# A change to a kernel

A Trainium2 kernel in raw Bass. Each change is traced through the code before it is run; then its result is given, and at the end why.

## The inputs

From the reference program:

~~~python
kernel_name = 'mk_xattn_ffn_d4_seqx_r8_d3de52'
~~~

The reference program's inputs, by name, type and shape:

~~~text
x: float32 [8, 128, 512]
ctx_4096: float32 [8, 128, 512]
pos_BxS2: int32 [8, 128]
mask_Bx1x4096_ff1: float32 [8, 1, 512]
mask_BxSxS2_ik0: int32 [8, 128, 128]
L0_xattn_Wq: float32 [64, 128]
L0_xattn_bq: float32 [64]
L0_xattn_Wk: float32 [64, 128]
L0_xattn_bk: float32 [64]
L0_xattn_Wv: float32 [64, 128]
L0_xattn_bv: float32 [64]
L0_xattn_Wo: float32 [128, 64]
L0_xattn_bo: float32 [128]
L0_ffn_A: float32 [8, 16, 512]
L0_ffn_B: float32 [8, 512, 16]
L0_ffn_Wr: float32 [8, 512]
L0_ffn_br: float32 [8]
L1_xattn_conv_w: float32 [1, 2, 7]
L1_xattn_bn_gamma: float32 [1]
L1_xattn_bn_beta: float32 [1]
L1_ffn_W_base: float32 [512, 512]
L1_ffn_b_base: float32 [512]
L1_ffn_W_router: float32 [8, 512]
L1_ffn_lora_A: float32 [8, 16, 512]
L1_ffn_lora_B: float32 [8, 512, 16]
L2_xattn_Wq: float32 [512, 512]
L2_xattn_Wk: float32 [512, 128]
L2_xattn_Wv: float32 [512, 128]
L2_xattn_Wo: float32 [512, 512]
L2_ffn_W_gate: float32 [1376, 512]
L2_ffn_W_up: float32 [1376, 512]
L2_ffn_W_down: float32 [512, 1376]
L3_xattn_Wq: float32 [512, 4096]
L3_xattn_Wk: float32 [512, 1024]
L3_xattn_Wv: float32 [512, 1024]
L3_xattn_Wo: float32 [4096, 512]
L3_ffn_up: float32 [16, 32, 128]
L3_ffn_down: float32 [16, 128, 32]
L3_ffn_perm: int32 [512]
~~~

## The kernel

This version passes the check below. Parts that the changes do not touch are left out, as marked.

~~~python
from contextlib import ExitStack
import concourse.bass as bass
from concourse import mybir
from concourse.alu_op_type import AluOpType as ALU
import numpy as np
F32 = mybir.dt.float32
F32R = mybir.dt.float32r
BF16 = mybir.dt.bfloat16
I32 = mybir.dt.int32
ACT = mybir.ActivationFunctionType
AX = mybir.AxisListType
P = 128
B = 8
D = 512
KT = D // P
TOK = B * P
HALF = TOK // 2
F2 = 1376
FT = [P] * (F2 // P) + [F2 % P]
FGROUPS = [range(0, 4), range(4, 8), range(8, 11)]
RING, STAGE = 10, 5
N_CRUCIAL = 76
N_REST = P - N_CRUCIAL
ROUNDS = 7
DUMMY, TAKEN = 3.0e38, -3.4028234663852886e38
BIG = 1.0e9
EPS = 1e-5
U_L0F = 0
U_L1F = U_L0F + 2
U_L2X = U_L1F + 6
U_L2F = U_L2X + 19
U_L3X = U_L2F + 3 * len(FT)
U_L3F = U_L3X + 80
N_UNITS = U_L3F + 2
C_RA, C_RM, C_EXT, C_ONE = range(4)
C_IOTA = 4
N_CON = C_IOTA + KT
# ... lines 38 to 41 left out
def constants():
    p = np.arange(P)
    con = np.zeros((P, N_CON), np.float32)
    hi = p % 2 == 0
    con[:, C_RA], con[:, C_RM] = np.where(hi, 1, -1), np.where(hi, 0, 1)
    con[:, C_EXT] = p + 192
    con[:, C_ONE] = p % 32 == 24
    for k in range(KT):
        con[:, C_IOTA + k] = p + P * k
    t = np.arange(512, dtype=np.float32)[:, None]
    inv = (1.0 / np.float32(10000.0) ** (np.arange(0, P, 2, dtype=np.float32) / np.float32(P))).astype(np.float32)
    ang = np.concatenate([t * inv, t * inv], 1).astype(np.float32)
    sin = np.sin(ang)
    sin[:, :64] *= -1
    tabs = np.stack([np.cos(ang), sin]).astype(np.float32).reshape(2, KT, P, P)
    rep = np.zeros((P, 8, P), np.float32)
    e = np.arange(8)
    for i in range(4):
        which, half = i // 2, i % 2
        for h in range(4):
            row = 64 * which + 8 * (4 * half + h)
            for part, places in enumerate((((0, 16), (8,)), ((0, 8), (16,)))[which]):
                for at in places:
                    rep[row + e, 2 * i + part, 32 * h + at + e] = 1
    r = np.arange(32) % 16
    pick4 = np.zeros((32, 4, P), np.float32)
    block4 = np.zeros((32, 4, P), np.float32)
    pick4[np.arange(32), r // 4] = -1
    block4[np.arange(32), r % 4] = 1
    place = np.zeros((B, B, P), np.float32)
    for b in range(B):
        place[b, b, 24::32] = 1
    rep = np.concatenate([rep.reshape(P, 8 * P), np.zeros((P, 8 * P), np.float32)], 1)
    rep[:32, 8 * P:8 * P + 512] = pick4.reshape(32, 512)
    return {"rep": rep, "block4": block4, "place": place, "con": con, "ident": np.eye(P, dtype=np.float32), "tabs": tabs,
            "iota": np.broadcast_to(np.arange(512, dtype=np.float32), (P, 512)).copy()}
def lay_out(i):
    c = np.ascontiguousarray
    def tiles(w):
        return w.reshape(KT, P, -1).transpose(1, 0, 2).reshape(P, -1)
    def lora(a):
        return a.reshape(P, -1)
    units = [tiles(lora(i["L0_ffn_A"]).T), i["L0_ffn_B"].transpose(0, 2, 1).reshape(P, D)]
# ... lines 85 to 87 left out
    wq = i["L2_xattn_Wq"].reshape(D, 2, 4, 4, 16).transpose(0, 1, 3, 2, 4)
    wq = np.repeat(wq[:, :, :, :, None], 2, 4).reshape(D, 2, 4, P)
    wo = i["L2_xattn_Wo"].reshape(2, 4, 4, 16, D).transpose(0, 2, 1, 3, 4)
    wo = np.concatenate([wo, np.zeros_like(wo)], 3).reshape(2, 4, P, D)
    wk = np.repeat(i["L2_xattn_Wk"].reshape(D, 2, 4, 1, 16), 2, 3).reshape(D, 2, P)
    for s in range(2):
        q = [tiles(wq[:, s, r]) for r in range(4)]
        units += q + [tiles(wk[:, s]), tiles(i["L2_xattn_Wv"])] if s == 0 else [tiles(wk[:, s])] + q
        units += [wo[s, r] for r in range(4)]
# ... lines 97 to 130 left out
X_BEFORE = [B * n for n in (0, 1, 2, 3, 4, 6, 9, 17)]
# ... lines 132 to 135 left out
XD_CX = B * 4
XD_L2X = B * 4
XD_L2F = B * 6
XD_L3X = B * 9
XD_L3F = B * 17
XD_END = B * 18
# ... lines 142 to 145 left out
LN_L2X = (4, 2)
LN_L2F = (5, 3)
# ... lines 148 to 150 left out
    def __init__(self, step):
        self.step, self.next = step, 0
    def upto(self, n):
        while self.next < min(n, N_UNITS):
            self.step(self.next)
            self.next += 1
def program(nc, d, out):
    with ExitStack() as ctx:
        def sem(name):
            return ctx.enter_context(nc.semaphore(name))
        def sb(name, shape, dt=F32, where=ctx):
            return where.enter_context(nc.sbuf_tensor(name, shape, dt))
        bank = [ctx.enter_context(nc.psum_tensor(f"bank{i}", [P, 512], F32)) for i in range(8)]
        X = sb("X", [P, B, D])
# ... lines 165 to 167 left out
        probs = sb("probs", [P, 3, 512])
        probsT = sb("probsT", [P, 3, 512])
        nbias = sb("nbias", [P, 4, 4])
        psums = sb("psums", [P, 4, 4])
        rsums = sb("rsums", [P, 4, 4])
        xn = sb("xn", [P, 4, D])
        ident = sb("ident", [P, P])
        con = sb("con", [P, N_CON])
# ... lines 176 to 237 left out
        er = ExitStack()
        tabs = sb("tabs", [P, 2, KT, P], F32, er)
        pos_i = sb("pos_i", [P, TOK], I32, er)
        hot = sb("hot", [P, KT, TOK], F32, er)
# ... lines 242 to 251 left out
        ef.close()
# ... lines 253 to 265 left out
        er.close()
        eA.close()
        eB = ExitStack()
        xTh_b = sb("xTh_b", [P, KT, TOK], F32R, eB)
        xTl_b = sb("xTl_b", [P, KT, TOK], F32R, eB)
        cx = ExitStack()
        cTh = sb("cTh", [P, KT, TOK], F32R, cx)
        cTl = sb("cTl", [P, KT, TOK], F32R, cx)
        e2 = ExitStack()
        q2 = sb("q2", [P, 4, TOK], F32, e2)
        k2 = sb("k2", [P, TOK], F32, e2)
        v2 = sb("v2", [P, B, 8, 32], F32, e2)
        onT_h = sb("onT_h", [P, 2, 512], F32R, e2)
        onT_l = sb("onT_l", [P, 2, 512], F32R, e2)
# ... lines 280 to 286 left out
        e3 = ExitStack()
# ... lines 288 to 295 left out
        e3.close()
# ... lines 297 to 310 left out
        ctx_n = stage[:, 3:5, :]
# ... lines 312 to 315 left out
        def f32(ap):
            return ap.bitcast(F32)
# ... lines 318 to 333 left out
        v_chain = sem("v_chain")
        p_chain = sem("p_chain")
        ln_st, ln_mv, ln_rstd, ln_xn, ln_t, ln_hi, ln_lo = [sem(f"ln_{n}") for n in ("st", "mv", "rstd", "xn", "t", "hi", "lo")]
        ln_ve = sem("ln_ve")
        x_done = sem("x_done")
        chains = {}
        def link(eng, chain, ins):
            chains[chain.name] = chains.get(chain.name, 0) + 1
            ins.then_inc(chain, 1)
            eng.wait_ge(chain, chains[chain.name])
        owed = [0]
        def mm3(out_ap, wh, wl, mh, ml, start, stop):
            ins = nc.tensor.matmul(out_ap, wh, mh, start=start, stop=False)
            if owed[0]:
                ins.then_inc(w_used, owed[0])
                owed[0] = 0
            nc.tensor.matmul(out_ap, wh, ml, start=False, stop=False)
            return nc.tensor.matmul(out_ap, wl, mh, start=False, stop=stop)
        def place_of(u):
            return (u + 8) % RING
        def slot(u):
            return ring_h[:, place_of(u), :], ring_l[:, place_of(u), :]
        def col(k, parts=slice(None)):
            return con[parts, k:k + 1]
        def ln_step(v, n_ln, b):
            if 1 <= b <= B:
                if X_BEFORE[n_ln]:
                    v.wait_ge(x_done, X_BEFORE[n_ln] - B + b)
                nc.vector.bn_stats(stats[:, b - 1, :], X[:, b - 1, :]).then_inc(ln_st, 1)
            if b >= 2:
                v.wait_ge(ln_st, B * n_ln + b - 1)
                nc.vector.bn_aggr(mv[:, b - 2, :], stats[:, b - 2, :]).then_inc(ln_mv, 1)
        def ln_pool(g, n_ln):
            for b in range(B + 1):
                if b < B:
                    g.wait_ge(ln_mv, B * n_ln + b + 1)
                    nc.gpsimd.tensor_scalar(vare[:, b:b + 1], mv[:, b, 1:2], EPS, 1.0, ALU.add, ALU.mult).then_inc(ln_ve, 1)
                if b >= 1:
                    g.wait_ge(ln_ve, B * n_ln + b)
                    nc.gpsimd.tensor_tensor(rstd[:, b - 1:b], vare[:, b - 1:b], mhalf[:, b - 1:b], ALU.pow).then_inc(ln_rstd, 1)
# ... lines 374 to 377 left out
        def by_tile(ap):
            return ap.rearrange("p (k t) -> p k t", k=KT)
        def ln_dve(v, n_ln, n, th, tl):
            def low_half(b):
                v.wait_ge(ln_hi, B * n + b + 1)
                cut = slice(b * P, (b + 1) * P)
                nc.vector.tensor_tensor(tl[:, :, cut], by_tile(bank[6 + b % 2][:]),
                                        f32(th[:, :, cut]), ALU.subtract).then_inc(ln_lo, 1)
            for b in range(B):
                if b >= 4:
                    v.wait_ge(ln_t, B * n + b - 3)
                ln_norm(v, n_ln, b, xn[:, b % 4, :]).then_inc(ln_xn, 1)
                if b >= 2:
                    low_half(b - 2)
            low_half(B - 2)
            low_half(B - 1)
        def ln_pe(t, n):
            for b in range(B):
                t.wait_ge(ln_xn, B * n + b + 1)
                if b >= 2:
                    t.wait_ge(ln_lo, B * n + b - 1)
                for k in range(KT):
                    ins = nc.tensor.transpose(bank[6 + b % 2][:, k * P:(k + 1) * P],
                                              xn[:, b % 4, k * P:(k + 1) * P], ident[:, :])
                ins.then_inc(ln_t, 1)
        def ln_act(a, n, th):
            for b in range(B):
                a.wait_ge(ln_t, B * n + b + 1)
                nc.scalar.activation(th[:, :, b * P:(b + 1) * P], by_tile(bank[6 + b % 2][:]),
                                     ACT.Copy).then_inc(ln_hi, 1)
# ... lines 408 to 460 left out
        f_tl = sem("f_tl")
        f_y = sem("f_y")
        def router_act(a, i):
            a.wait_ge(f_mx, i + 1)
            nc.scalar.activation(sc[:, 0, :, :], lg[:, :, 0:8], ACT.Exp).then_inc(f_e, 1)
            for j in range(2):
                a.wait_ge(f_t, 2 * i + j + 1)
                nc.scalar.activation(lowT_h[:, j * 512:(j + 1) * 512], bank[4 + j][:], ACT.Copy).then_inc(f_th, 1)
# ... lines 469 to 568 left out
        c_lo = sem("c_lo")
        def chunk(k):
            return (probs, probsT)[k % 2][:, 0:2, :].rearrange("p a f -> p (a f)")
        a2_pj = sem("a2_pj")
        a2_pf = sem("a2_pf")
        a2_one = sem("a2_one")
        a2_s = sem("a2_s")
        a2_mx = sem("a2_mx")
        a2_e = sem("a2_e")
        a2_t = sem("a2_t")
        a2_pt = sem("a2_pt")
        a2_pv = sem("a2_pv")
        a2_rc = sem("a2_rc")
        a2_pn = sem("a2_pn")
        a2_oh = sem("a2_oh")
        a2_ol = sem("a2_ol")
        a2_y = sem("a2_y")
        def pj2(s, j):
            return 12 + j if s else (j - 2) % 12 if j < 10 and j >= 2 else 8 + (j if j < 2 else j - 8)
        def unit2(s, kind, r=0):
            return U_L2X + ({"q": 0, "k": 4, "v": 5, "o": 6} if s == 0 else {"k": 10, "q": 11, "o": 15})[kind] + r
# ... lines 590 to 627 left out
        def _(sp):
# ... lines 629 to 679 left out
            if XD_CX:
                sp.wait_ge(x_done, B)
            for k in range(KT):
                if k == 2:
                    load.upto(U_L2X + 10)
# ... lines 685 to 702 left out
        def _(g):
# ... lines 704 to 739 left out
            lo.upto(U_L2X + 4)
            lo.upto(U_L2X + 4)
            ln_pool(g, LN_L2X[0])
            lo.upto(U_L2X + 10)
# ... lines 744 to 747 left out
            lo.upto(U_L2X + 12)
            for n in range(64):
                g.wait_ge(a2_rc, n + 1)
                pb = by_tile(xn[:, n % 4, :])
                nc.gpsimd.tensor_tensor(pb, pb, rsums[:, n % 4, :].unsqueeze(2).to_broadcast((P, 4, P)), ALU.mult).then_inc(a2_pn, 1)
                if n == 31:
                    lo.upto(U_L2X + 16)
                elif n == 32:
                    lo.upto(U_L2X + 20)
                elif n % 32 >= 16 and n % 4 == 0:
                    lo.upto(U_L2X + 12 + n // 32 * 8 + (n % 32 - 12) // 4)
            lo.upto(U_L2X + 25)
# ... lines 760 to 788 left out
        def _(a):
# ... lines 790 to 905 left out
            router_act(a, 1)
            hi.upto(U_L2X + 4)
            def context_hi(k):
                if XD_CX:
                    a.wait_ge(x_done, XD_CX)
                a.wait_ge(s_ctxT[k % 2], 16 * (k // 2 + 1))
                nc.scalar.activation(cTh[:, k, :], chunk(k), ACT.Copy).then_inc(c_hi, 1)
            def copied2(s, j):
                i = pj2(s, j)
                a.wait_ge(a2_pj, i + 1)
                half = j if j < 2 else (j - 2) // 4
                c = slice(half * HALF, (half + 1) * HALF)
                if j < 2:
                    nc.scalar.activation(k2[:, c], bank[6 + i % 2][:], ACT.Copy).then_inc(a2_pf, 1)
                else:
                    nc.scalar.activation(q2[:, (j - 2) % 4, c], bank[6 + i % 2][:], ACT.Copy, scale=-0.25).then_inc(a2_pf, 1)
            hi.upto(U_L2X + 4)
            for s in range(2):
                if s == 0:
                    ln_act(a, LN_L2X[1], xTh_b)
                    for j in range(2, 10):
                        copied2(0, j)
                        if j == 2:
                            hi.upto(U_L2X + 10)
                        if j < 2 + KT:
                            context_hi(j - 2)
                    copied2(0, 0)
                    copied2(0, 1)
                    a.wait_ge(a2_one, 1)
                    for half in range(2):
                        a.wait_ge(a2_pj, 11 + half)
                        nc.scalar.activation(v2[:, 4 * half:4 * half + 4, :, 0:16],
                                             bank[6 + half][:].rearrange("p (b h e) -> p b h e", b=4, h=8), ACT.Copy).then_inc(a2_pf, 1)
                    hi.upto(U_L2X + 12)
                else:
                    for j in range(2):
                        copied2(s, j)
                    hi.upto(U_L2X + 20)
                    for j in range(2, 10):
                        copied2(s, j)
                for l in range(37):
                    n = 32 * s + l
                    m = n - 3
                    if 3 <= l < 35:
                        a.wait_ge(a2_t, m + 1)
                        if m >= 3:
                            a.wait_ge(a2_pv, m - 2)
                        nc.scalar.activation(probsT[:, m % 3, :], bank[3 + m % 2][:], ACT.Copy).then_inc(a2_pt, 1)
                    if l < 32:
                        a.wait_ge(a2_mx, n + 1)
                        if n >= 4:
                            a.wait_ge(a2_t, n - 3)
                        for r in range(4):
                            c = slice(r * P, (r + 1) * P)
                            ins = nc.scalar.activation(xn[:, n % 4, c], bank[n % 3][:, c], ACT.Exp,
                                                       bias=nbias[:, n % 4, r:r + 1], scale=-1.0,
                                                       accum_out=psums[:, n % 4, r:r + 1])
                        ins.then_inc(a2_e, 1)
                    if l >= 8 and l % 4 == 0:
                        m = 8 * s + (l - 8) // 4
                        a.wait_ge(a2_pv, 4 * m + 4)
                        if m >= 2:
                            a.wait_ge(a2_y, m - 1)
                        nc.scalar.activation(onT_h[:, m % 2, :], bank[5 + m % 2][:], ACT.Copy).then_inc(a2_oh, 1)
                    if l >= 16 and l % 4 == 0 and l < 32:
                        hi.upto(U_L2X + 12 + 8 * s + (l - 12) // 4)
                hi.upto(U_L2X + (16 if s == 0 else 25))
            def high2(n, group, i):
                a.wait_ge(g_h, n + 1)
                if i:
                    a.wait_ge(g_y, B * i)
                f, half = n // 2 - group[0], n % 2
                nc.scalar.activation(hid_h[:, f, half * HALF:(half + 1) * HALF], hid[:, n % 2, :], ACT.Copy).then_inc(g_hh, 1)
# ... lines 979 to 1060 left out
        def _(v):
# ... lines 1062 to 1081 left out
            def tiles_of(k):
                return range(k // ROUNDS * 4, k // ROUNDS * 4 + 4)
# ... lines 1084 to 1241 left out
            nc.vector.memset(v2[:, :, :, :], 0.0).then_inc(a2_one, 1)
            ln_dve(v, *LN_L2X, xTh_b, xTl_b)
            for s in range(2):
                for l in range(42):
                    n = 32 * s + l
                    if 10 <= l < 39 and l % 4 == 2:
                        b = (l - 10) // 4
                        v.wait_ge(a2_y, 8 * s + b + 1)
                        if s:
                            v.wait_ge(x_done, XD_L2X + B)
                        nc.vector.tensor_tensor(X[:, b, :], X[:, b, :], bank[7][:], ALU.add).then_inc(x_done, 1)
                        if s:
                            ln_step(v, LN_L2F[0], b)
                    if 1 <= l < 33:
                        m = n - 1
                        v.wait_ge(a2_e, m + 1)
                        if m >= 4:
                            v.wait_ge(a2_pn, m - 3)
                        nc.vector.reciprocal(rsums[:, m % 4, :], psums[:, m % 4, :]).then_inc(a2_rc, 1)
                    if l < 32:
                        v.wait_ge(a2_s, n + 1)
                        nc.vector.tensor_reduce(nbias[:, n % 4, :], by_tile(bank[n % 3][:]), AX.X, ALU.min).then_inc(a2_mx, 1)
                    if 9 <= l < 38 and l % 4 == 1:
                        m = 8 * s + (l - 9) // 4
                        v.wait_ge(a2_oh, m + 1)
                        nc.vector.tensor_tensor(onT_l[:, m % 2, :], bank[5 + m % 2][:], f32(onT_h[:, m % 2, :]),
                                                ALU.subtract).then_inc(a2_ol, 1)
            ln_step(v, LN_L2F[0], B)
            ln_step(v, LN_L2F[0], B + 1)
            def low2(n, group):
                v.wait_ge(g_hh, n + 1)
                f, half = n // 2 - group[0], n % 2
                c = slice(half * HALF, (half + 1) * HALF)
                nc.vector.tensor_tensor(hid_l[:, f, c], hid[:, n % 2, :], f32(hid_h[:, f, c]), ALU.subtract).then_inc(g_hl, 1)
# ... lines 1276 to 1396 left out
        def _(t):
            used = [0]
            def unit(u):
                t.wait_ge(w_lo, u + 1)
                return slot(u)
# ... lines 1402 to 1588 left out
            def piece2(i, uh, ul, th, tl, half):
                if i >= 2:
                    t.wait_ge(a2_pf, i - 1)
                for k in range(KT):
                    kc, c = slice(k * P, (k + 1) * P), slice(half * HALF, (half + 1) * HALF)
                    ins = mm3(bank[6 + i % 2][:], uh[:, kc], ul[:, kc], th[:, k, c], tl[:, k, c], k == 0, k == KT - 1)
                ins.then_inc(a2_pj, 1)
            def queries2(s):
                for half in range(2):
                    for r in range(4):
                        uh, ul = unit(unit2(s, "q", r))
                        piece2(pj2(s, 2 + 4 * half + r), uh, ul, xTh_b, xTl_b, half)
                owed[0] += 4
            def keys2(s):
                uh, ul = unit(unit2(s, "k"))
                for half in range(2):
                    piece2(pj2(s, half), uh, ul, cTh, cTl, half)
                owed[0] += 1
            for s in range(2):
                if s == 0:
                    ln_pe(t, LN_L2X[1])
                    t.wait_ge(ln_lo, B * (LN_L2X[1] + 1))
                    queries2(0)
                    t.wait_ge(c_lo, KT)
                    keys2(0)
                    uh, ul = unit(unit2(0, "v"))
                    for half in range(2):
                        t.wait_ge(a2_pf, 9 + half)
                        for b in range(4 * half, 4 * half + 4):
                            o, c = bank[6 + half][:, b % 4 * P:(b % 4 + 1) * P], slice(b * P, (b + 1) * P)
                            for k in range(KT):
                                kc = slice(k * P, (k + 1) * P)
                                ins = mm3(o, cTh[:, k, c], cTl[:, k, c], uh[:, kc], ul[:, kc], k == 0, k == KT - 1)
                        ins.then_inc(a2_pj, 1)
                    owed[0] += 1
                else:
                    t.wait_ge(x_done, XD_L2X + B)
                    keys2(1)
                    queries2(1)
                t.wait_ge(a2_pf, 12 if s == 0 else 22)
                for l in range(41):
                    n = 32 * s + l
                    if l < 32:
                        b, gr = l // 4, slice(32 * (l % 4), 32 * (l % 4) + 16)
                        c = slice(b * P, (b + 1) * P)
                        if n >= 3:
                            t.wait_ge(a2_e, n - 2)
                        for r in range(4):
                            ins = nc.tensor.matmul(bank[n % 3][:, r * P:(r + 1) * P], q2[gr, r, c], k2[gr, c], start=True, stop=True)
                        ins.then_inc(a2_s, 1)
                    m = n - 3
                    if 3 <= l < 35:
                        t.wait_ge(a2_pn, m + 1)
                        if m >= 2:
                            t.wait_ge(a2_pt, m - 1)
                        for r in range(4):
                            c = slice(r * P, (r + 1) * P)
                            ins = nc.tensor.transpose(bank[3 + m % 2][:, c], xn[:, m % 4, c], ident[:, :])
                        ins.then_inc(a2_t, 1)
                    m = n - 4
                    if 4 <= l < 36:
                        t.wait_ge(a2_pt, m + 1)
                        o = m // 4
                        if m % 4 == 0 and o >= 2:
                            t.wait_ge(a2_ol, o - 1)
                        gr = 32 * (m % 4)
                        nc.tensor.matmul(bank[5 + o % 2][gr:gr + 32, :], v2[:, o % 8, 4 * s + m % 4, :], probsT[:, m % 3, :],
                                         start=True, stop=True, tile_position=(0, gr)).then_inc(a2_pv, 1)
                    if l >= 9 and l % 4 == 1:
                        m = 8 * s + (l - 9) // 4
                        t.wait_ge(a2_ol, m + 1)
                        if m % 8:
                            t.wait_ge(x_done, XD_L2X + m)
                        for r in range(4):
                            c = slice(r * P, (r + 1) * P)
                            uh, ul = unit(unit2(s, "o", r))
                            ins = mm3(bank[7][:], onT_h[:, m % 2, c], onT_l[:, m % 2, c], uh, ul, r == 0, r == 3)
                        ins.then_inc(a2_y, 1)
                owed[0] += 4
# ... lines 1668 to 1822 left out
def kernel(**inputs):
# ... lines 1824 to 1829 left out
    for name, a in lay_out({k: _np.asarray(v) for k, v in inputs.items()}).items():
        arrays[f"in_{name}_dram"] = a
        d[name] = nc.dram_tensor(f"in_{name}_dram", a.shape, _mybir.dt.from_np(a.dtype), kind="ExternalInput").ap()
    out = nc.dram_tensor("out_0_dram", (B, P, D), _mybir.dt.float32, kind="ExternalOutput").ap()
# ... lines 1834 to 1837 left out
~~~

## The check

Each version is built for the chip and then run in the instruction-level simulator with its race detector on. The run must end, and the outputs must be finite and agree with the reference within bounds. A version can fail by a data race, a semaphore race, a deadlock, NaN or inf, wrong values, a read of memory that it has not written, or a refusal by the build. The simulator fills memory that was never written with NaN and refuses most reads of bytes that still belong to an earlier tile. The race detector takes semaphore waits and drains, with what follows from them, as order. Queue order serves between TensorE's matmuls and transposes, except in the row-tile case below; on another engine it does not order a compute instruction's write after an earlier compute instruction's read, whatever the distance. It also counts as data races, when nothing orders them, two engines on one PSUM bank and 32-partition quadrant, reads included; two matmuls from different row tiles of one tiling mode into one bank and quadrant; and two Pool instructions in which different Q7 cores both read or both write the same 16 partitions, the cores being counted from each operand's start partition. A wait on an engine's compute instruction covers its earlier compute instructions. Most reads of SBUF or PSUM bytes last written under another tensor's name are refused, padding included.

## Change 1, to the kernel above

~~~diff
--- before.py
+++ after.py
@@ -28,13 +28,14 @@
 U_L0F = 0
 U_L1F = U_L0F + 2
 U_L2X = U_L1F + 6
-U_L2F = U_L2X + 19
+U_L2F = U_L2X + 10
 U_L3X = U_L2F + 3 * len(FT)
 U_L3F = U_L3X + 80
 N_UNITS = U_L3F + 2
 C_RA, C_RM, C_EXT, C_ONE = range(4)
 C_IOTA = 4
-N_CON = C_IOTA + KT
+C_BLK = C_IOTA + KT
+N_CON = C_BLK + 8
 W0QK, W0V, W0O = 0, 128, 192
 N_W0 = 320
 B0V, B0F, N_B0 = 128, 192, 704
@@ -48,6 +49,8 @@
     con[:, C_ONE] = p % 32 == 24
     for k in range(KT):
         con[:, C_IOTA + k] = p + P * k
+    for h in range(8):
+        con[:, C_BLK + h] = p // 16 == h
     t = np.arange(512, dtype=np.float32)[:, None]
     inv = (1.0 / np.float32(10000.0) ** (np.arange(0, P, 2, dtype=np.float32) / np.float32(P))).astype(np.float32)
     ang = np.concatenate([t * inv, t * inv], 1).astype(np.float32)
@@ -85,15 +88,10 @@
     wb = i["L1_ffn_W_base"].T
     units += [tiles(lora(i["L1_ffn_lora_A"]).T)] + [wb[k * P:(k + 1) * P] for k in range(KT)]
     units += [i["L1_ffn_lora_B"].transpose(0, 2, 1).reshape(P, D)]
-    wq = i["L2_xattn_Wq"].reshape(D, 2, 4, 4, 16).transpose(0, 1, 3, 2, 4)
-    wq = np.repeat(wq[:, :, :, :, None], 2, 4).reshape(D, 2, 4, P)
-    wo = i["L2_xattn_Wo"].reshape(2, 4, 4, 16, D).transpose(0, 2, 1, 3, 4)
-    wo = np.concatenate([wo, np.zeros_like(wo)], 3).reshape(2, 4, P, D)
-    wk = np.repeat(i["L2_xattn_Wk"].reshape(D, 2, 4, 1, 16), 2, 3).reshape(D, 2, P)
-    for s in range(2):
-        q = [tiles(wq[:, s, r]) for r in range(4)]
-        units += q + [tiles(wk[:, s]), tiles(i["L2_xattn_Wv"])] if s == 0 else [tiles(wk[:, s])] + q
-        units += [wo[s, r] for r in range(4)]
+    wq = i["L2_xattn_Wq"].reshape(D, 8, 4, 16)
+    units += [tiles(i["L2_xattn_Wk"]), tiles(i["L2_xattn_Wv"])] + [tiles(wq[:, :, r]) for r in range(4)]
+    wo = i["L2_xattn_Wo"].reshape(2, 4, 2, 32, D).transpose(0, 2, 1, 3, 4).reshape(4, P, D)
+    units += [wo[j] for j in range(4)]
     zeros = np.zeros((D, P - FT[-1]), np.float32)
     gate, up, down = i["L2_ffn_W_gate"].T, i["L2_ffn_W_up"].T, i["L2_ffn_W_down"].T
     gate, up = np.concatenate([gate, zeros], 1), np.concatenate([up, zeros], 1)
@@ -128,17 +126,17 @@
     }
     out.update(constants())
     return {k: c(v) for k, v in out.items()}
-X_BEFORE = [B * n for n in (0, 1, 2, 3, 4, 6, 9, 17)]
+X_BEFORE = [B * n for n in (0, 1, 2, 3, 4, 5, 8, 16)]
 XD_L0A = B * 0
 XD_L0F = B * 1
 XD_L1X = B * 2
 XD_L1F = B * 3
-XD_CX = B * 4
+XD_CX = B * 3
 XD_L2X = B * 4
-XD_L2F = B * 6
-XD_L3X = B * 9
-XD_L3F = B * 17
-XD_END = B * 18
+XD_L2F = B * 5
+XD_L3X = B * 8
+XD_L3F = B * 16
+XD_END = B * 17
 LN_L0A = (0, 0)
 LN_L0F = (1, 0)
 LN_L1X = (2, 1)
@@ -235,10 +233,6 @@
         ea.close()
         e0.close()
         g0h, g0l, upd = xnh, xnl, pvs
-        er = ExitStack()
-        tabs = sb("tabs", [P, 2, KT, P], F32, er)
-        pos_i = sb("pos_i", [P, TOK], I32, er)
-        hot = sb("hot", [P, KT, TOK], F32, er)
         ef = ExitStack()
         xTh_a = sb("xTh_a", [P, KT, TOK], F32R, ef)
         xTl_a = sb("xTl_a", [P, KT, TOK], F32R, ef)
@@ -249,6 +243,11 @@
         rt = sb("rt", [P, 4, B], F32, ef)
         sc = sb("sc", [P, 2, B, 8], F32, ef)
         t8 = sb("t8", [P, B, 8], F32, ef)
+        er = ExitStack()
+        tabs = sb("tabs", [P, 2, KT, P], F32, er)
+        pos_i = sb("pos_i", [P, TOK], I32, er)
+        hot = sb("hot", [P, KT, TOK], F32, er)
+        er.close()
         ef.close()
         ex = ExitStack()
         xnf = sb("xnf", [P, B, D], F32, ex)
@@ -263,20 +262,23 @@
         tmpx = sb("tmpx", [P, 2, 512], F32, ex)
         ones_f = sb("ones_f", [P, P], F32, ex)
         ex.close()
-        er.close()
         eA.close()
         eB = ExitStack()
         xTh_b = sb("xTh_b", [P, KT, TOK], F32R, eB)
-        xTl_b = sb("xTl_b", [P, KT, TOK], F32R, eB)
+        el = ExitStack()
+        xTl_b = sb("xTl_b", [P, KT, TOK], F32R, el)
+        el.close()
+        v2 = sb("v2", [P, B, 8, 48], F32, eB)
+        kh2 = sb("kh2", [P, TOK], F32R, eB)
         cx = ExitStack()
-        cTh = sb("cTh", [P, KT, TOK], F32R, cx)
-        cTl = sb("cTl", [P, KT, TOK], F32R, cx)
         e2 = ExitStack()
-        q2 = sb("q2", [P, 4, TOK], F32, e2)
-        k2 = sb("k2", [P, TOK], F32, e2)
-        v2 = sb("v2", [P, B, 8, 32], F32, e2)
-        onT_h = sb("onT_h", [P, 2, 512], F32R, e2)
-        onT_l = sb("onT_l", [P, 2, 512], F32R, e2)
+        qh = sb("qh", [P, 4, TOK], F32R, e2)
+        ql = sb("ql", [P, 4, TOK], F32R, e2)
+        on2 = sb("on2", [P, 2, 256], F32, e2)
+        onT_h = sb("onT_h", [P, 2, 256], F32R, e2)
+        onT_l = sb("onT_l", [P, 2, 256], F32R, e2)
+        one2 = sb("one2", [P, 48], F32, e2)
+        rs2 = sb("rs2", [P, 256], F32, e2)
         e2.close()
         eg = ExitStack()
         silu = sb("silu", [P, 2, 512], F32, eg)
@@ -293,6 +295,8 @@
         o3l = sb("o3l", [P, 2, 512], F32R, e3)
         mask3 = sb("mask3", [P, B, P], I32, e3)
         big = sb("big", [P, P], F32, e3)
+        cTh = sb("cTh", [P, KT, TOK], F32R, e3)
+        cTl = sb("cTl", [P, KT, TOK], F32R, e3)
         e3.close()
         cx.close()
         e4 = ExitStack()
@@ -308,6 +312,9 @@
         e4.close()
         eB.close()
         t2h, t2l = xTh_b, xTl_b
+        kbh = xTh_b[:, 0:2, :].rearrange("r a (h j) -> r a h j", h=8)
+        kbl = xTh_b[:, 2:4, :].rearrange("r a (h j) -> r a h j", h=8)
+        kl2 = (probs[:, 2, :], probsT[:, 2, :])
         ctx_n = stage[:, 3:5, :]
         q0b = ring_h[:, 0:8, :].rearrange("r (a p) (h j) -> r a p h j", a=2, h=4)
         k0b = ring_l[:, 0:8, :].rearrange("r (a p) (h j) -> r a p h j", a=2, h=4)
@@ -391,7 +398,7 @@
                     low_half(b - 2)
             low_half(B - 2)
             low_half(B - 1)
-        def ln_pe(t, n):
+        def ln_pe(t, n, then=None):
             for b in range(B):
                 t.wait_ge(ln_xn, B * n + b + 1)
                 if b >= 2:
@@ -400,6 +407,8 @@
                     ins = nc.tensor.transpose(bank[6 + b % 2][:, k * P:(k + 1) * P],
                                               xn[:, b % 4, k * P:(k + 1) * P], ident[:, :])
                 ins.then_inc(ln_t, 1)
+                if then:
+                    then(b)
         def ln_act(a, n, th):
             for b in range(B):
                 a.wait_ge(ln_t, B * n + b + 1)
@@ -570,23 +579,25 @@
         def chunk(k):
             return (probs, probsT)[k % 2][:, 0:2, :].rearrange("p a f -> p (a f)")
         a2_pj = sem("a2_pj")
-        a2_pf = sem("a2_pf")
-        a2_one = sem("a2_one")
+        a2_qh = sem("a2_qh")
+        a2_ql = sem("a2_ql")
+        a2_z = sem("a2_z")
+        a2_kb = sem("a2_kb")
         a2_s = sem("a2_s")
-        a2_mx = sem("a2_mx")
+        a2_sb = sem("a2_sb")
+        a2_t = sem("a2_t")
         a2_e = sem("a2_e")
-        a2_t = sem("a2_t")
-        a2_pt = sem("a2_pt")
         a2_pv = sem("a2_pv")
-        a2_rc = sem("a2_rc")
-        a2_pn = sem("a2_pn")
+        a2_on = sem("a2_on")
         a2_oh = sem("a2_oh")
         a2_ol = sem("a2_ol")
         a2_y = sem("a2_y")
-        def pj2(s, j):
-            return 12 + j if s else (j - 2) % 12 if j < 10 and j >= 2 else 8 + (j if j < 2 else j - 8)
-        def unit2(s, kind, r=0):
-            return U_L2X + ({"q": 0, "k": 4, "v": 5, "o": 6} if s == 0 else {"k": 10, "q": 11, "o": 15})[kind] + r
+        HEAD = (0, 2, 1, 3)
+        N2 = 64
+        def pair2(j):
+            return (probs, probsT)[j % 2]
+        def cols2(b):
+            return slice(b * P, (b + 1) * P)
         g_p = sem("g_p")
         g_s = sem("g_s")
         g_h = sem("g_h")
@@ -677,11 +688,8 @@
             nc.sync.dma_start(tabs[:, :, :, :], d["tabs"].rearrange("a k p j -> p a k j")).then_inc(s_tab, 16)
             load.upto(U_L1F + 6)
             load.upto(U_L2X + 4)
-            if XD_CX:
-                sp.wait_ge(x_done, B)
+            sp.wait_ge(x_done, XD_CX)
             for k in range(KT):
-                if k == 2:
-                    load.upto(U_L2X + 10)
                 if k >= 2:
                     sp.wait_ge(c_lo, k - 1)
                 nc.sync.dma_start(chunk(k), d["contextT"][k]).then_inc(s_ctxT[k % 2], 16)
@@ -737,26 +745,40 @@
             link(g, p_chain, nc.gpsimd.tensor_scalar(zs[:, 4, :], zs[:, 3, :], EPS, 1.0, ALU.add, ALU.mult))
             nc.gpsimd.tensor_tensor(zs[:, 5, :], zs[:, 4, :], mhalf[:, 0:2], ALU.pow).then_inc(x_rs, 1)
             ln_pool(g, LN_L1F[0])
-            lo.upto(U_L2X + 4)
-            lo.upto(U_L2X + 4)
-            ln_pool(g, LN_L2X[0])
-            lo.upto(U_L2X + 10)
+            lo.upto(U_L1F + 6)
             for k in range(KT):
                 g.wait_ge(c_hi, k + 1)
                 g.wait_ge(s_ctxT[k % 2], 16 * (k // 2 + 1))
                 nc.gpsimd.tensor_tensor(cTl[:, k, :], chunk(k), f32(cTh[:, k, :]), ALU.subtract).then_inc(c_lo, 1)
-            lo.upto(U_L2X + 12)
-            for n in range(64):
-                g.wait_ge(a2_rc, n + 1)
-                pb = by_tile(xn[:, n % 4, :])
-                nc.gpsimd.tensor_tensor(pb, pb, rsums[:, n % 4, :].unsqueeze(2).to_broadcast((P, 4, P)), ALU.mult).then_inc(a2_pn, 1)
-                if n == 31:
-                    lo.upto(U_L2X + 16)
-                elif n == 32:
-                    lo.upto(U_L2X + 20)
-                elif n % 32 >= 16 and n % 4 == 0:
-                    lo.upto(U_L2X + 12 + n // 32 * 8 + (n % 32 - 12) // 4)
-            lo.upto(U_L2X + 25)
+            lo.upto(U_L2X + 4)
+            lo.upto(U_L2X + 5)
+            ln_pool(g, LN_L2X[0])
+            lo.upto(U_L2X + 10)
+            g.wait_ge(a2_pj, 8)
+            link(g, p_chain, nc.gpsimd.memset(one2[:, :], 0.0))
+            nc.gpsimd.memset(one2[:, 16:32], 1.0)
+            nc.gpsimd.memset(v2[:, :, :, 0:16], 0.0)
+            nc.gpsimd.memset(v2[:, :, :, 32:48], 0.0).then_inc(a2_z, 1)
+            def blocks2(gr):
+                b, s = gr // 2, gr % 2
+                g.wait_ge(a2_ql, 9 + b // 4)
+                if gr >= 4:
+                    g.wait_ge(a2_s, 4 * (gr - 4) + 4)
+                by = con[:, C_BLK + 4 * s:C_BLK + 4 * s + 4].unsqueeze(2).to_broadcast((P, 4, P))
+                hi_rows = f32(kh2)[:, cols2(b)].unsqueeze(1).to_broadcast((P, 4, P))
+                lo_rows = kl2[b // 4][:, b % 4 * P:(b % 4 + 1) * P].unsqueeze(1).to_broadcast((P, 4, P))
+                nc.gpsimd.tensor_tensor(kbh[:, b % 2, 4 * s:4 * s + 4, :], hi_rows, by, ALU.mult)
+                nc.gpsimd.tensor_tensor(kbl[:, b % 2, 4 * s:4 * s + 4, :], lo_rows, by, ALU.mult).then_inc(a2_kb, 1)
+            for gr in range(4):
+                blocks2(gr)
+            for gr in range(16):
+                if gr + 4 < 16:
+                    blocks2(gr + 4)
+                g.wait_ge(a2_oh, gr + 1)
+                nc.gpsimd.tensor_tensor(onT_l[:, gr % 2, :], on2[:, gr % 2, :], f32(onT_h[:, gr % 2, :]),
+                                        ALU.subtract).then_inc(a2_ol, 1)
+                if 4 <= gr < 10:
+                    lo.upto(U_L2F + gr - 3)
             ln_pool(g, LN_L2F[0])
             lo.upto(U_L3X)
             lo.upto(U_L3X + 6)
@@ -903,73 +925,42 @@
             nc.scalar.activation(zz[:, :, :], z[:, :, :], ACT.Exp, scale=-1.0).then_inc(x_e, 1)
             hi.upto(U_L1F + 6)
             ln_act(a, LN_L1F[1], xTh_a)
-            router_act(a, 1)
-            hi.upto(U_L2X + 4)
             def context_hi(k):
-                if XD_CX:
-                    a.wait_ge(x_done, XD_CX)
+                a.wait_ge(x_done, XD_CX)
                 a.wait_ge(s_ctxT[k % 2], 16 * (k // 2 + 1))
                 nc.scalar.activation(cTh[:, k, :], chunk(k), ACT.Copy).then_inc(c_hi, 1)
-            def copied2(s, j):
-                i = pj2(s, j)
+            for k in range(KT):
+                context_hi(k)
+            router_act(a, 1)
+            hi.upto(U_L2X + 5)
+            hi.upto(U_L2X + 10)
+            ln_act(a, LN_L2X[1], xTh_b)
+            for i in range(8):
                 a.wait_ge(a2_pj, i + 1)
-                half = j if j < 2 else (j - 2) // 4
-                c = slice(half * HALF, (half + 1) * HALF)
-                if j < 2:
-                    nc.scalar.activation(k2[:, c], bank[6 + i % 2][:], ACT.Copy).then_inc(a2_pf, 1)
-                else:
-                    nc.scalar.activation(q2[:, (j - 2) % 4, c], bank[6 + i % 2][:], ACT.Copy, scale=-0.25).then_inc(a2_pf, 1)
-            hi.upto(U_L2X + 4)
-            for s in range(2):
-                if s == 0:
-                    ln_act(a, LN_L2X[1], xTh_b)
-                    for j in range(2, 10):
-                        copied2(0, j)
-                        if j == 2:
-                            hi.upto(U_L2X + 10)
-                        if j < 2 + KT:
-                            context_hi(j - 2)
-                    copied2(0, 0)
-                    copied2(0, 1)
-                    a.wait_ge(a2_one, 1)
-                    for half in range(2):
-                        a.wait_ge(a2_pj, 11 + half)
-                        nc.scalar.activation(v2[:, 4 * half:4 * half + 4, :, 0:16],
-                                             bank[6 + half][:].rearrange("p (b h e) -> p b h e", b=4, h=8), ACT.Copy).then_inc(a2_pf, 1)
-                    hi.upto(U_L2X + 12)
-                else:
-                    for j in range(2):
-                        copied2(s, j)
-                    hi.upto(U_L2X + 20)
-                    for j in range(2, 10):
-                        copied2(s, j)
-                for l in range(37):
-                    n = 32 * s + l
-                    m = n - 3
-                    if 3 <= l < 35:
-                        a.wait_ge(a2_t, m + 1)
-                        if m >= 3:
-                            a.wait_ge(a2_pv, m - 2)
-                        nc.scalar.activation(probsT[:, m % 3, :], bank[3 + m % 2][:], ACT.Copy).then_inc(a2_pt, 1)
-                    if l < 32:
-                        a.wait_ge(a2_mx, n + 1)
-                        if n >= 4:
-                            a.wait_ge(a2_t, n - 3)
-                        for r in range(4):
-                            c = slice(r * P, (r + 1) * P)
-                            ins = nc.scalar.activation(xn[:, n % 4, c], bank[n % 3][:, c], ACT.Exp,
-                                                       bias=nbias[:, n % 4, r:r + 1], scale=-1.0,
-                                                       accum_out=psums[:, n % 4, r:r + 1])
-                        ins.then_inc(a2_e, 1)
-                    if l >= 8 and l % 4 == 0:
-                        m = 8 * s + (l - 8) // 4
-                        a.wait_ge(a2_pv, 4 * m + 4)
-                        if m >= 2:
-                            a.wait_ge(a2_y, m - 1)
-                        nc.scalar.activation(onT_h[:, m % 2, :], bank[5 + m % 2][:], ACT.Copy).then_inc(a2_oh, 1)
-                    if l >= 16 and l % 4 == 0 and l < 32:
-                        hi.upto(U_L2X + 12 + 8 * s + (l - 12) // 4)
-                hi.upto(U_L2X + (16 if s == 0 else 25))
+                c = slice(i // 4 * HALF, (i // 4 + 1) * HALF)
+                nc.scalar.activation(qh[:, i % 4, c], bank[i % 2][:], ACT.Copy, scale=-0.25).then_inc(a2_qh, 1)
+            for half in range(2):
+                nc.scalar.activation(kh2[:, half * HALF:(half + 1) * HALF], bank[4 + half][:], ACT.Copy).then_inc(a2_qh, 1)
+            a.wait_ge(a2_z, 1)
+            for half in range(2):
+                nc.scalar.activation(v2[:, 4 * half:4 * half + 4, :, 16:32],
+                                     bank[2 + half][:].rearrange("p (b h e) -> p b h e", b=4, h=8), ACT.Copy).then_inc(a2_qh, 1)
+            for l in range(2, N2 + 10):
+                m = l - 2
+                if m < N2:
+                    j = m // 2
+                    a.wait_ge(a2_t, m + 1)
+                    if j >= 2:
+                        a.wait_ge(a2_pv, j - 1)
+                    nc.scalar.activation(pair2(j)[:, m % 2, :], bank[2 + m % 2][:], ACT.Exp, scale=-1.0).then_inc(a2_e, 1)
+                if l >= 8 and l % 4 == 0:
+                    gr = l // 4 - 2
+                    a.wait_ge(a2_on, gr + 1)
+                    if gr >= 2:
+                        a.wait_ge(a2_y, gr - 1)
+                    nc.scalar.activation(onT_h[:, gr % 2, :], on2[:, gr % 2, :], ACT.Copy).then_inc(a2_oh, 1)
+                    if 4 <= gr < 10:
+                        hi.upto(U_L2F + gr - 3)
             def high2(n, group, i):
                 a.wait_ge(g_h, n + 1)
                 if i:
@@ -1239,33 +1230,42 @@
             ln_step(v, LN_L1F[0], B + 1)
             ln_dve(v, *LN_L1F, xTh_a, xTl_a)
             router_dve(v, 1, LN_L2X[0])
-            nc.vector.memset(v2[:, :, :, :], 0.0).then_inc(a2_one, 1)
             ln_dve(v, *LN_L2X, xTh_b, xTl_b)
-            for s in range(2):
-                for l in range(42):
-                    n = 32 * s + l
-                    if 10 <= l < 39 and l % 4 == 2:
-                        b = (l - 10) // 4
-                        v.wait_ge(a2_y, 8 * s + b + 1)
-                        if s:
-                            v.wait_ge(x_done, XD_L2X + B)
-                        nc.vector.tensor_tensor(X[:, b, :], X[:, b, :], bank[7][:], ALU.add).then_inc(x_done, 1)
-                        if s:
-                            ln_step(v, LN_L2F[0], b)
-                    if 1 <= l < 33:
-                        m = n - 1
-                        v.wait_ge(a2_e, m + 1)
-                        if m >= 4:
-                            v.wait_ge(a2_pn, m - 3)
-                        nc.vector.reciprocal(rsums[:, m % 4, :], psums[:, m % 4, :]).then_inc(a2_rc, 1)
-                    if l < 32:
-                        v.wait_ge(a2_s, n + 1)
-                        nc.vector.tensor_reduce(nbias[:, n % 4, :], by_tile(bank[n % 3][:]), AX.X, ALU.min).then_inc(a2_mx, 1)
-                    if 9 <= l < 38 and l % 4 == 1:
-                        m = 8 * s + (l - 9) // 4
-                        v.wait_ge(a2_oh, m + 1)
-                        nc.vector.tensor_tensor(onT_l[:, m % 2, :], bank[5 + m % 2][:], f32(onT_h[:, m % 2, :]),
-                                                ALU.subtract).then_inc(a2_ol, 1)
+            for i in range(8):
+                v.wait_ge(a2_qh, i + 1)
+                c = slice(i // 4 * HALF, (i // 4 + 1) * HALF)
+                nc.vector.scalar_tensor_tensor(ql[:, i % 4, c], bank[i % 2][:], -0.25, f32(qh[:, i % 4, c]),
+                                               ALU.mult, ALU.subtract).then_inc(a2_ql, 1)
+            for half in range(2):
+                v.wait_ge(a2_qh, 9 + half)
+                nc.vector.tensor_tensor(kl2[half], bank[4 + half][:], f32(kh2[:, half * HALF:(half + 1) * HALF]),
+                                        ALU.subtract).then_inc(a2_ql, 1)
+            def logits2(n):
+                v.wait_ge(a2_s, n + 1)
+                rows4 = by_tile(bank[n % 2][:])
+                link(v, v_chain, nc.vector.tensor_reduce(nbias[:, n % 4, :], rows4, AX.X, ALU.min))
+                if n >= 4:
+                    v.wait_ge(a2_t, n - 3)
+                nc.vector.tensor_tensor(by_tile(xn[:, n % 4, :]), rows4, nbias[:, n % 4, :].unsqueeze(2).to_broadcast((P, 4, P)),
+                                        ALU.subtract).then_inc(a2_sb, 1)
+            for l in range(N2 + 12):
+                if l < N2:
+                    logits2(l)
+                if l >= 7 and l % 4 == 3:
+                    gr = l // 4 - 1
+                    if gr < 16:
+                        v.wait_ge(a2_pv, 2 * gr + 2)
+                        if gr >= 2:
+                            v.wait_ge(a2_ol, gr - 1)
+                        link(v, v_chain, nc.vector.reciprocal(rs2[:, :], bank[4 + gr % 2][:, 256:512]))
+                        nc.vector.tensor_tensor(on2[:, gr % 2, :], bank[4 + gr % 2][:, 0:256], rs2[:, :],
+                                                ALU.mult).then_inc(a2_on, 1)
+                if l >= 14 and l % 8 == 6:
+                    b = (l - 14) // 8
+                    if b < B:
+                        v.wait_ge(a2_y, 2 * b + 2)
+                        nc.vector.tensor_tensor(X[:, b, :], X[:, b, :], bank[6 + b % 2][:], ALU.add).then_inc(x_done, 1)
+                        ln_step(v, LN_L2F[0], b)
             ln_step(v, LN_L2F[0], B)
             ln_step(v, LN_L2F[0], B + 1)
             def low2(n, group):
@@ -1586,85 +1586,95 @@
                 c = slice(b * P, (b + 1) * P)
                 mm3(bank[b % 4][:], lowT_h[:, c], lowT_l[:, c], bh, bl, False, True).then_inc(f_y, 1)
             owed[0] += 5
-            def piece2(i, uh, ul, th, tl, half):
-                if i >= 2:
-                    t.wait_ge(a2_pf, i - 1)
+            t.wait_ge(c_lo, KT)
+            t.wait_ge(f_tl, 4)
+            uh, ul = unit(U_L2X)
+            for half in range(2):
                 for k in range(KT):
                     kc, c = slice(k * P, (k + 1) * P), slice(half * HALF, (half + 1) * HALF)
-                    ins = mm3(bank[6 + i % 2][:], uh[:, kc], ul[:, kc], th[:, k, c], tl[:, k, c], k == 0, k == KT - 1)
+                    ins = mm3(bank[4 + half][:], uh[:, kc], ul[:, kc], cTh[:, k, c], cTl[:, k, c], k == 0, k == KT - 1)
+            owed[0] += 1
+            uh, ul = unit(U_L2X + 1)
+            for half in range(2):
+                t.wait_ge(x_done, XD_L2X - 1 + half)
+                for b in range(4 * half, 4 * half + 4):
+                    o, c = bank[2 + half][:, b % 4 * P:(b % 4 + 1) * P], slice(b * P, (b + 1) * P)
+                    for k in range(KT):
+                        kc = slice(k * P, (k + 1) * P)
+                        ins = mm3(o, cTh[:, k, c], cTl[:, k, c], uh[:, kc], ul[:, kc], k == 0, k == KT - 1)
+            owed[0] += 1
+            def queries2(i):
+                t.wait_ge(ln_lo, B * LN_L2X[1] + 4 * (i // 4) + 4)
+                if i >= 2:
+                    t.wait_ge(a2_ql, i - 1)
+                uh, ul = unit(U_L2X + 2 + i % 4)
+                for k in range(KT):
+                    kc, c = slice(k * P, (k + 1) * P), slice(i // 4 * HALF, (i // 4 + 1) * HALF)
+                    ins = mm3(bank[i % 2][:], uh[:, kc], ul[:, kc], xTh_b[:, k, c], xTl_b[:, k, c], k == 0, k == KT - 1)
                 ins.then_inc(a2_pj, 1)
-            def queries2(s):
-                for half in range(2):
-                    for r in range(4):
-                        uh, ul = unit(unit2(s, "q", r))
-                        piece2(pj2(s, 2 + 4 * half + r), uh, ul, xTh_b, xTl_b, half)
-                owed[0] += 4
-            def keys2(s):
-                uh, ul = unit(unit2(s, "k"))
-                for half in range(2):
-                    piece2(pj2(s, half), uh, ul, cTh, cTl, half)
-                owed[0] += 1
-            for s in range(2):
-                if s == 0:
-                    ln_pe(t, LN_L2X[1])
-                    t.wait_ge(ln_lo, B * (LN_L2X[1] + 1))
-                    queries2(0)
-                    t.wait_ge(c_lo, KT)
-                    keys2(0)
-                    uh, ul = unit(unit2(0, "v"))
-                    for half in range(2):
-                        t.wait_ge(a2_pf, 9 + half)
-                        for b in range(4 * half, 4 * half + 4):
-                            o, c = bank[6 + half][:, b % 4 * P:(b % 4 + 1) * P], slice(b * P, (b + 1) * P)
-                            for k in range(KT):
-                                kc = slice(k * P, (k + 1) * P)
-                                ins = mm3(o, cTh[:, k, c], cTl[:, k, c], uh[:, kc], ul[:, kc], k == 0, k == KT - 1)
-                        ins.then_inc(a2_pj, 1)
-                    owed[0] += 1
+            ln_pe(t, LN_L2X[1], lambda b: queries2(0) if b == 5 else None)
+            for i in range(1, 8):
+                queries2(i)
+            owed[0] += 4
+            def scores2(n):
+                gr, r = n // 4, HEAD[n % 4]
+                b, s = gr // 2, gr % 2
+                if n % 4 == 0:
+                    t.wait_ge(a2_kb, gr + 1)
+                if n == 0:
+                    t.wait_ge(a2_ql, 8)
+                if n >= 2:
+                    t.wait_ge(a2_sb, n - 1)
+                mm3(bank[n % 2][:], qh[:, r, cols2(b)], ql[:, r, cols2(b)], kbh[:, b % 2, 4 * s:4 * s + 4, :],
+                    kbl[:, b % 2, 4 * s:4 * s + 4, :], True, True).then_inc(a2_s, 1)
+            def turned2(m):
+                t.wait_ge(a2_sb, m + 1)
+                if m >= 2:
+                    t.wait_ge(a2_e, m - 1)
                 else:
-                    t.wait_ge(x_done, XD_L2X + B)
-                    keys2(1)
-                    queries2(1)
-                t.wait_ge(a2_pf, 12 if s == 0 else 22)
-                for l in range(41):
-                    n = 32 * s + l
-                    if l < 32:
-                        b, gr = l // 4, slice(32 * (l % 4), 32 * (l % 4) + 16)
-                        c = slice(b * P, (b + 1) * P)
-                        if n >= 3:
-                            t.wait_ge(a2_e, n - 2)
-                        for r in range(4):
-                            ins = nc.tensor.matmul(bank[n % 3][:, r * P:(r + 1) * P], q2[gr, r, c], k2[gr, c], start=True, stop=True)
-                        ins.then_inc(a2_s, 1)
-                    m = n - 3
-                    if 3 <= l < 35:
-                        t.wait_ge(a2_pn, m + 1)
-                        if m >= 2:
-                            t.wait_ge(a2_pt, m - 1)
-                        for r in range(4):
-                            c = slice(r * P, (r + 1) * P)
-                            ins = nc.tensor.transpose(bank[3 + m % 2][:, c], xn[:, m % 4, c], ident[:, :])
-                        ins.then_inc(a2_t, 1)
-                    m = n - 4
-                    if 4 <= l < 36:
-                        t.wait_ge(a2_pt, m + 1)
-                        o = m // 4
-                        if m % 4 == 0 and o >= 2:
-                            t.wait_ge(a2_ol, o - 1)
-                        gr = 32 * (m % 4)
-                        nc.tensor.matmul(bank[5 + o % 2][gr:gr + 32, :], v2[:, o % 8, 4 * s + m % 4, :], probsT[:, m % 3, :],
-                                         start=True, stop=True, tile_position=(0, gr)).then_inc(a2_pv, 1)
-                    if l >= 9 and l % 4 == 1:
-                        m = 8 * s + (l - 9) // 4
-                        t.wait_ge(a2_ol, m + 1)
-                        if m % 8:
-                            t.wait_ge(x_done, XD_L2X + m)
-                        for r in range(4):
-                            c = slice(r * P, (r + 1) * P)
-                            uh, ul = unit(unit2(s, "o", r))
-                            ins = mm3(bank[7][:], onT_h[:, m % 2, c], onT_l[:, m % 2, c], uh, ul, r == 0, r == 3)
-                        ins.then_inc(a2_y, 1)
-                owed[0] += 4
+                    t.wait_ge(a2_qh, 12)
+                for h in range(4):
+                    c = slice(h * P, (h + 1) * P)
+                    ins = nc.tensor.transpose(bank[2 + m % 2][:, c], xn[:, m % 4, c], ident[:, :])
+                ins.then_inc(a2_t, 1)
+            def outputs2(j):
+                gr, odd = j // 2, j % 2
+                b, s = gr // 2, gr % 2
+                t.wait_ge(a2_e, 2 * j + 2)
+                if not odd:
+                    if gr >= 2:
+                        t.wait_ge(a2_on, gr - 1)
+                    else:
+                        t.wait_ge(a2_ql, 10)
+                at = 0 if odd else 16
+                for part in range(2):
+                    for h in range(4):
+                        w = one2[:, at:at + 32] if part else v2[:, b, 4 * s + h, at:at + 32]
+                        o = bank[4 + gr % 2][32 * h:32 * h + 32, 256 * part:256 * part + 256].rearrange("p (a i) -> p a i", a=2)
+                        ins = nc.tensor.matmul(o, w, pair2(j)[:, 0:2, h * P:(h + 1) * P], start=not odd and not part, stop=bool(odd and part),
+                                               tile_position=(0, 32 * h))
+                ins.then_inc(a2_pv, 1)
+            def projected2(gr, a):
+                b, s = gr // 2, gr % 2
+                if a == 0:
+                    t.wait_ge(a2_ol, gr + 1)
+                    if s == 0 and b >= 2:
+                        t.wait_ge(x_done, XD_L2X + b - 1)
+                c = slice(a * P, (a + 1) * P)
+                uh, ul = unit(U_L2X + 6 + 2 * s + a)
+                ins = mm3(bank[6 + b % 2][:], onT_h[:, gr % 2, c], onT_l[:, gr % 2, c], uh, ul, s == 0 and a == 0, s == 1 and a == 1)
+                if a == 1:
+                    ins.then_inc(a2_y, 1)
+            for l in range(N2 + 6):
+                if l < N2:
+                    scores2(l)
+                if 2 <= l < N2 + 2:
+                    turned2(l - 2)
+                if l >= 4 and l % 2 == 0 and l < N2 + 4:
+                    outputs2((l - 4) // 2)
+                if l >= 8 and l % 4 < 2:
+                    projected2(l // 4 - 2, l % 4)
+            owed[0] += 4
             ln_pe(t, LN_L2F[1])
             t.wait_ge(ln_lo, B * (LN_L2F[1] + 1))
             u = U_L2F
~~~

### Trace

1. Hunks in order.
- U_L2F becomes U_L2X + 10. C_BLK adds 8 columns to `con`. L2X weights become 10 units: k, v, four q, four o.
- x_done constants drop by 8 from L2F on, and XD_CX becomes 24.
- SBUF: `er` moves above `ef`. `v2` and `kh2` lie over `xTl_b`. `cTh` and `cTl` move to the end of `e3`. `qh`, `ql`, `on2`, `one2`, `rs2` are new.
- Views `kbh`, `kbl` lie over `xTh_b`, and `kl2` over the third slots of probs and probsT.
- `ln_pe` gains `then`. The semaphores a2_qh, a2_ql, a2_z, a2_kb, a2_sb, a2_on are new.
- SP, Pool, ACT, DVE and PE bodies of L2X are rewritten. PSUM: queries and scores in banks 0/1, V and transposes in 2/3, keys and outputs in 4/5, projection in 6/7.

2. Layout. `xTl_b` takes 4·1024·4 = 16384 bytes. `v2` takes 8·8·48·4 = 12288 and `kh2` 4096, so together they cover it exactly. Can they be written too early? Pool has `g.wait_ge(a2_pj, 8)` before its memsets, and ACT waits `a2_pj` up to 8 before `kh2`. The eighth query is the last reader of `xTl_b`. Closed. Where `cTh` ends up relative to `ef`, `er` and `eg` depends on left-out sizes, as do the users of `tabs` and `hot`.

3. Units. U_L2X = 8, so k is 8, v 9, q 10..13, o 14..17. ACT `hi.upto(18)` needs slots of units up to 7. The five owed uses are credited on the first key matmul, which needs `w_lo >= 9`. Pool gives that in `lo.upto(U_L0F + RING)`. The stage for unit 17 presumably needs unit 12 consumed, and `lo.upto(U_L2X + 5)` precedes `ln_pool`. The step bodies are left out, but no printed wait forms a cycle here.

4. Banks before the loop. Keys go to banks 4/5 after `f_tl >= 4`. V goes to banks 2/3 after x_done 31 and 32, which are the adds of b = 6 (bank 2) and b = 7 (bank 3). Queries in banks 0/1 follow x_done 32, and later ones wait `a2_ql >= i - 1`. `queries2(0)` after b = 5 waits ln_lo 20, which DVE reaches in `low_half(3)` during its own b = 5. No cycle.

5. Scores arithmetic. For n = 0, r = 0 and group 0: `qh` holds rows 16·head + e, and `kbh` holds keys masked by p // 16 == h, so columns (h, key) are right. HEAD gives r = 0, 2 to even j and 1, 3 to odd j. Even j takes `v2[..., 16:48]`, V then zeros, giving rows 0..15 of each quadrant. Odd j takes zeros then V, giving rows 16..31. This matches the order of `wo` as (s, a, h, 32). The even part 0 starts each quadrant and clears its bits over the whole bank, so part 1 overwrites columns 256..511 and odd j adds to both. The values agree.

6. Is `kbh[:, b % 2, 4 * s:4 * s + 4, :]` against a two-dimensional `bank[n % 2][:]` legal? It has 4·128 = 512 elements on both sides. Whether the builder wants equal shapes, and whether `f32(kh2)` works on an unsliced tensor, is not shown by any printed line. Neither carries the verdict.

7. Rotation of buffers. Scores n waits `a2_sb >= n - 1`, so the reader of n - 2 is finished. The write to `xn[n % 4]` waits `a2_t >= n - 3`. Exp of pair j waits `a2_pv >= j - 1`. Blocks gr wait `a2_s >= 4(gr - 4) + 4`. All match their depth.

8. Does `rs2` have an unordered write after read on DVE? For gr up to 14 a linked `tensor_reduce` lies between. For gr = 15, at l = 67, no logits remain after l = 63. DVE waits `a2_pv >= 32`. PE issues outputs j = 31 at l = 66, after `projected2(14, 0)` at l = 64, which waits `a2_ol >= 15`. That value requires a2_oh 15 and so a2_on 15, the multiply of gr = 14. Ordered.

9. Last trips of each engine's loop.
- PE: `range(N2 + 6)` ends at l = 69. Outputs end with j = 31 at l = 66. Projection at l = 68, 69 is gr = 15. So a2_y reaches 16.
- DVE: `gr = l // 4 - 1` is guarded by `if gr < 16`, so gr runs 0..15 and a2_on receives 16 increments. X adds are guarded by `b < B`, the last at l = 70.
- Pool: gr runs 0..15, and a2_ol reaches 16.
- ACT: `for l in range(2, N2 + 10)` runs l = 2..73. Exp is guarded by `m < N2`. The second branch, `if l >= 8 and l % 4 == 0`, has no guard. l = 8 gives gr = 0, l = 40 gives 8, l = 68 gives 15, and l = 72 gives 72 // 4 - 2 = 16.

10. Does l = 72 really occur, and can its wait be met? 72 is below 74, so the trip is emitted. It issues `a.wait_ge(a2_on, gr + 1)`, that is a2_on >= 17. The only increment of a2_on is `.then_inc(a2_on, 1)` on the DVE multiply, executed 16 times. The semaphore is created by this change, and no other hunk increments it. So the wait can never pass.

11. What follows on the other engines? ACT stops before `high2` and the L2F `ln_act`. PE in `ln_pe(t, LN_L2F[1])` waits at b = 2 for ln_lo from DVE, and DVE's `low_half` waits for ln_hi from ACT. All stop. The output is never written, so this wait is not harmless.

12. Remaining places. X_BEFORE[5] = 40 makes `ln_step` wait x_done 32 + b for X[b - 1], which agrees with adds reaching 33 + b. Slots for units 18..23 need 14 uses, and the first scores matmul brings `w_used` to that many. These hold.

13. Weighing. The ACT wait for a2_on 17 against 16 increments is certain on every schedule. The unseen layout and the two builder questions are only possible faults. The forecast is a hang at the end of the L2 cross-attention.

Verdict before the run: it deadlocks (chance of passing: 3 in 100).

### Result

The version deadlocked.

~~~text
DeadlockException: Deadlock detected!
simulate(): machine quiescent with 26 timeline(s) still parked — deadlock:
  core 0 I-11417: parked on SemWait { wait: SyncWait { sync_type: semaphore, id: 131, ant_name: Some("ln_lo"), wait_mode: sem_ge_imm, wait_value: Some(25), wait_reg: None }, receive_overhead_ns: 29 }
  core 0 I-2573: parked on SemWait { wait: SyncWait { sync_type: semaphore, id: 214, ant_name: Some("a2_on"), wait_mode: sem_ge_imm, wait_value: Some(17), wait_reg: None }, receive_overhead_ns: 4 }
  core 0 I-346: parked on SemWait { wait: SyncWait { sync_type: semaphore, id: 121, ant_name: Some("w_lo"), wait_mode: sem_ge_imm, wait_value: Some(25), wait_reg: None }, receive_overhead_ns: 0 }
  core 0 I-6210: parked on SemWait { wait: SyncWait { sync_type: semaphore, id: 130, ant_name: Some("ln_hi"), wait_mode: sem_ge_imm, wait_value: Some(25), wait_reg: None }, receive_overhead_ns: 7 }
  core 0 I-972: parked on SemWait { wait: SyncWait { sync_type: semaphore, id: 120, ant_name: Some("w_hi"), wait_mode: sem_ge_imm, wait_value: Some(25), wait_reg: None }, receive_overhead_ns: 35 }
[cut]
~~~

## Trying a fix

Steps 9 and 10 found this fault: I-2573 is parked on a2_on for 17, against 16 increments, from `range(2, N2 + 10)`. The ln_hi and ln_lo waits for 25 follow as in step 11. ACT's loop must end before l = 72; the message is cut.

~~~diff
--- before.py
+++ after.py
@@ -946,5 +946,5 @@
                 nc.scalar.activation(v2[:, 4 * half:4 * half + 4, :, 16:32],
                                      bank[2 + half][:].rearrange("p (b h e) -> p b h e", b=4, h=8), ACT.Copy).then_inc(a2_qh, 1)
-            for l in range(2, N2 + 10):
+            for l in range(2, N2 + 8):
                 m = l - 2
                 if m < N2:
~~~

The loop now ends at l = 71. Exp still reaches m = 63 at l = 65, and the second branch ends with gr = 15 at l = 68, so a2_oh still reaches 16 and the wait for 17 is gone. No buffer or increment changes. The first hang hid everything from the L2 feed-forward on, where the nine fewer units shift ring and stage places and left-out layout could matter. That leaves moderate doubt. Chance of passing: 77 in 100.

The patched version passed the check.

The run confirms that ending ACT's loop at l = 71 cures the deadlock and that the ring, stage and layout doubts draw no complaint in this check; the patched version was not run on a chip. No overlap or part of the change is given up. "ACT's loop must end before l = 72" is too strong: a `gr < 16` guard, as on DVE, would also do. "No buffer or increment changes" overlooks the unreachable seventeenth a2_oh increment.

## Why change 1 failed

The rule comes from the code's own count of increments: a wait for at least a count can pass only if the producers reach it. Before the change the branch was equally unguarded, but `range(37)` ended it at l = 36, where it asked for exactly the last PV increment of that pass over `s`. The Trainium skill's page "Debugging Trainium Hangs" lists an unsatisfiable semaphore wait as a cause of hangs, so a chip would hang too (not run).

The trace in hindsight. The forecast of a hang was right, and steps 9, 10 and 11 decided it. The patched version keeps every line that step 6 doubted, so the operand shapes of the scores matmul and `f32(kh2)` are accepted by the builder, and the layout left open in step 2 draws no complaint. The remark on unit 17's stage in step 3 ("presumably") was a guess, and that step rested on left-out step bodies.

To carry over. When a rewritten software pipeline gives each engine its own loop bound, compute the last index at which each branch runs, guarded or not, and compare the semaphore value it waits for with the producer's total of increments.
